# A change to a kernel

A Trainium2 kernel in raw Bass. Each change is traced through the code before it is run; then its result is given, and at the end why.

## The inputs

From the reference program:

~~~python
kernel_name = 'mk_sandwich_d2_jaxref_r8_7ec8b8'
~~~

The reference program's inputs, by name, type and shape:

~~~text
L0_attn_x: float32 [16, 256, 128]
L0_attn_in_proj_w: float32 [128, 512]
L0_attn_conv_w: float32 [256, 4]
L0_attn_conv_b: float32 [256]
L0_attn_x_proj_w: float32 [256, 40]
L0_attn_dt_proj_w: float32 [8, 256]
L0_attn_dt_proj_b: float32 [256]
L0_attn_A_log: float32 [256, 16]
L0_attn_D_param: float32 [256]
L0_attn_out_proj_w: float32 [256, 128]
L0_ffn_wq: float32 [128, 128]
L0_ffn_bq: float32 [128]
L0_ffn_wk: float32 [128, 128]
L0_ffn_bk: float32 [128]
L0_ffn_wv: float32 [128, 128]
L0_ffn_bv: float32 [128]
L0_ffn_wo: float32 [128, 128]
L0_ffn_bo: float32 [128]
L0_ffn_ln1_g: float32 [128]
L0_ffn_ln1_b: float32 [128]
L0_ffn_ln2_g: float32 [128]
L0_ffn_ln2_b: float32 [128]
L0_ffn_wr: float32 [128, 8]
L0_ffn_w1: float32 [8, 128, 512]
L0_ffn_b1: float32 [8, 512]
L0_ffn_w2: float32 [8, 512, 128]
L0_ffn_b2: float32 [8, 128]
L1_attn_W_qkv: float32 [128, 384]
L1_attn_b_qkv: float32 [384]
L1_attn_W_out: float32 [128, 128]
L1_attn_b_out: float32 [128]
L1_ffn_wqkv: float32 [2, 128, 1536]
L1_ffn_q_scale: float32 [2, 64]
L1_ffn_k_scale: float32 [2, 64]
L1_ffn_wo: float32 [2, 512, 128]
L1_ffn_ln_g: float32 [2, 128]
L1_ffn_ln_b: float32 [2, 128]
L1_ffn_w1: float32 [2, 128, 682]
L1_ffn_b1: float32 [2, 682]
L1_ffn_w2: float32 [2, 341, 128]
L1_ffn_b2: float32 [2, 128]
~~~

## The kernel

This version passes the check below. Parts that the changes do not touch are left out, as marked.

~~~python
from contextlib import ExitStack
import numpy as np
import concourse.bass as bass
from concourse import mybir
F32 = mybir.dt.float32
BF16 = mybir.dt.bfloat16
ALU = mybir.AluOpType
ACT = mybir.ActivationFunctionType
AX = mybir.AxisListType
P = 128
NB, T, C = 16, 256, 128
NTOK = NB * T
EPS = 1e-5
def at_least(eng, sem, value):
    if not isinstance(value, int) or value > 0:
        eng.wait_ge(sem, value)
class Steps:
    def __init__(self, eng, sem, per=0):
        self.eng, self.sem, self.per, self.n, self.base = eng, sem, per, 0, 0
# ... lines 20 to 36 left out
    def sem(self, name):
        self.sems.append(self.ctx.enter_context(self.nc.semaphore(f"{self.tag}_{name}")))
        return self.sems[-1]
# ... lines 40 to 49 left out
def layout_mamba(a):
    xp = a["L0_attn_x_proj_w"].reshape(2, P, 40).transpose(1, 0, 2)
    bc = xp[:, :, 8:40]
    sel = np.zeros((96, 32, P), np.float32)
    for k in range(96):
        sel[k, k % 32] = 1.0
    return {
# ... lines 57 to 59 left out
        "xp_w": np.ascontiguousarray(np.concatenate([bc, bc, bc, xp[:, :, 0:8]], axis=2)),
# ... lines 61 to 64 left out
        "sel": sel.astype(mybir.dt.np(BF16)),
        "sel8": np.ascontiguousarray(sel[:, 0:8, :]).astype(mybir.dt.np(BF16)),
# ... lines 67 to 153 left out
            f"qk_scale_{n}": rows(row).reshape(P, 2, 2, 64),
            f"w1p_{n}": w1.reshape(P, 6, P),
            f"w2p_{n}": np.ascontiguousarray(w2.reshape(3, P, C).transpose(1, 0, 2)),
            f"b1p_{n}": np.ascontiguousarray(b1.reshape(6, P).T),
            f"b2_row_{n}": rows(a["L1_ffn_b2"][n]),
            f"ln_g_col_{n}": columns(a["L1_ffn_ln_g"][n]),
            f"ln_b_col_{n}": columns(a["L1_ffn_ln_b"][n]),
        }
    return out
def phase_mamba(nc, w, x_dram, x1_dram):
    NG, GT, NCH, SQ = 8, 512, 4, 2
    NS, H, KC = 16, 2, 4
    AHEAD, B_AHEAD = 2, 3
    xv = x_dram.rearrange("(g c p) n -> g p c n", c=NCH, p=P)
    ov = x1_dram.rearrange("(g c p) n -> g p c n", c=NCH, p=P)
    with ExitStack() as ctx:
        m = Arena(nc, ctx, "m")
        ident = m.sb("ident", [P, P])
        in_w = m.sb("in_w", [P, 512])
        convb = m.sb("convb", [P, 256, KC])
        conv_w = m.sb("conv_w", [P, KC, 256])
        conv_b = m.sb("conv_b", [P, H])
        xp_w = m.sb("xp_w", [P, H, 104])
        dt_w = m.sb("dt_w", [P, 256])
        dt_b = m.sb("dt_b", [P, H])
        a_neg = m.sb("a_neg", [P, H, NS])
        d_col = m.sb("d_col", [P, H])
        d_diag = m.sb("d_diag", [P, H, P])
        out_w = m.sb("out_w", [P, H, C])
        sel = m.sb("sel", [96, 32, P], BF16)
# ... lines 184 to 191 left out
        u = [m.sb(f"u{i}", [P, H, GT]) for i in range(2)]
        gz = [m.sb(f"gz{i}", [P, H, GT]) for i in range(2)]
        dt = [m.sb(f"dt{i}", [P, H, SQ, T]) for i in range(2)]
        dtu = [m.sb(f"dtu{i}", [P, H, GT]) for i in range(2)]
        bc = [m.sb(f"bc{i}", [96, GT], BF16) for i in range(2)]
        rest = m.sb("rest", [96, GT])
        mid = m.sb("mid", [96, GT], BF16)
        rest2 = m.sb("rest2", [96, GT])
        dtr = m.sb("dtr", [P, GT])
        e_abs = m.sb("e_abs", [P, H, GT])
        lnp = m.sb("lnp", [P, H, GT])
        da = [m.sb(f"da{i}", [P, H, SQ, T]) for i in range(4)]
        bsb = [m.sb(f"bsb{i}", [P, GT]) for i in range(4)]
        bu = [m.sb(f"bu{i}", [P, H, GT]) for i in range(4)]
        hs = [m.sb(f"hs{i}", [P, H, GT]) for i in range(2)]
        prod = [m.sb(f"prod{i}", [P, H, GT]) for i in range(2)]
        yg = m.sb("yg", [P, H, GT])
# ... lines 209 to 214 left out
        b_ps = [m.ps(f"b_ps{i}") for i in range(2)]
        c_ps = m.ps("c_ps")
        y_ps = [m.ps(f"y_ps{h}") for h in range(H)]
        pr = [m.ps(f"pr{i}") for i in range(2)]
        po = m.ps("po")
        w_in = m.sem("w_in")
        x_in = [m.sem(f"x_in{i}") for i in range(2)]
        x1_out = [m.sem(f"x1_out{i}") for i in range(2)]
        pre_step, post_step, act_step = m.sem("pre_step"), m.sem("post_step"), m.sem("act_step")
        w_ready, a_exp = m.sem("w_ready"), m.sem("a_exp")
        var_ready, rstd_ready, xn_ready = m.sem("var_ready"), m.sem("rstd_ready"), m.sem("xn_ready")
# ... lines 226 to 232 stand in the diff
        NW = 11
        with nc.Block() as block:
            @block.sync
            def _(sp):
                for dst, src in ((ident[:, :], w["ident"]), (in_w[:, :], w["L0_attn_in_proj_w"]),
                                 (convb[:, :, :].rearrange("p d k -> p (d k)"), w["conv_rep"]),
                                 (conv_b[:, :], w["conv_b_col"]),
                                 (xp_w[:, :, :], w["xp_w"]), (dt_w[96:104, :], w["L0_attn_dt_proj_w"]),
                                 (dt_b[:, :], w["dt_b_col"]), (a_neg[:, :, :], w["A_col"]),
                                 (d_col[:, :], w["D_col"]), (out_w[:, :, :], w["out_w"]),
                                 (sel[:, :, :], w["sel"])):
# ... lines 244 to 257 left out
                    sp.wait_ge(x1_out[p], 16 * NG // 2)
            @block.gpsimd
            def _(pool):
                pool.wait_ge(w_ready, 1)
                def pre_rstd(g):
                    pool.wait_ge(var_ready, g + 1)
                    nc.gpsimd.tensor_tensor(rstd[:, :], ve[:, :], mhalf[:, :], ALU.pow).then_inc(rstd_ready, 1)
                def post_rstd(g):
                    pool.wait_ge(ovar_ready, g + 1)
# ... lines 267 to 286 stand in the diff
                    body(2 * k + 2, 0)
                body(NG - 1, 1, last=True)
                post_rstd(NG - 1)
            @block.tensor
            def _(pe):
                pe.wait_ge(w_ready, 1)
                def transposes(g, p):
                    pe.wait_ge(xn_ready, g + 1)
                    at_least(pe, dt_rd, 2 * g - 1)
# ... lines 296 to 314 left out
                def project(g, p):
                    pe.wait_ge(u_sb, 4 * g + 3)
                    for h in range(H):
                        last = pe.matmul(pr[1][0:104, :], xp_w[:, h, :], u[p][:, h, :], start=(h == 0), stop=(h == 1))
                    last.then_inc(bc_mm, 1)
                def step_size(g, p, h):
                    if h == 0:
                        pe.wait_ge(u_sb, 4 * g + 4)
                        pe.wait_ge(bc_hi, 2 * g + 2)
                    else:
                        pe.wait_ge(rest_rd, g + 1)
# ... lines 326 to 336 stand in the diff
                    pe.matmul(c_ps[:, :], sel[:, NS + s, :], bc[p][:, :], start=True, stop=True).then_inc(cc_mm, 1)
                def add_state(g, p, s):
                    n = g * NS + s
                    pe.wait_ge(prod_rd, n + 1)
                    if s == 0:
                        at_least(pe, yg_rd, g)
                    for h in range(H):
                        last = pe.matmul(y_ps[h][:, :], ident[:, :], prod[s % 2][:, h, :], start=(s == 0), stop=False)
                    last.then_inc(y_acc, 1)
                def add_skip(g, p):
                    for h in range(H):
                        last = pe.matmul(y_ps[h][:, :], d_diag[:, h, :], u[p][:, h, :], start=False, stop=True)
                    last.then_inc(y_mm, 1)
                def out_proj(g):
                    pe.wait_ge(yg_rd, g + 1)
                    at_least(pe, on_rd, g)
                    for c in range(NCH):
                        for h in range(H):
                            last = pe.matmul(po[:, c * P:(c + 1) * P], yg[:, h, c * P:(c + 1) * P], out_w[:, h, :],
                                             start=(h == 0), stop=(h == 1))
# ... lines 357 to 367 stand in the diff
                            out_proj(g - 1)
                        if not last:
                            if s == 2:
                                transposes(g + 1, 1 - p)
                            if 3 <= s < 7:
                                inner(g + 1, 1 - p, (s - 3) // 2, range(KC // 2) if s % 2 else range(KC // 2, KC))
                            if s == 7:
                                inner(g + 1, 1 - p, 2)
                                inner(g + 1, 1 - p, 3)
                            if s == 8:
                                project(g + 1, 1 - p)
                            if s == 9:
                                step_size(g + 1, 1 - p, 0)
                                step_size(g + 1, 1 - p, 1)
                    add_state(g, p, NS - 1)
                    add_skip(g, p)
                transposes(0, 0)
                for j in range(4):
                    inner(0, 0, j)
# ... lines 387 to 394 stand in the diff
                    body(2 * k + 2, 0)
                for k in range(0, 1):
                    turns(k)
                with pe.Fori(1, NG // 2 - 1) as k:
                    turns(k)
                body(NG - 1, 1, last=True)
                out_proj(NG - 1)
            @block.scalar
            def _(act):
# ... lines 404 to 406 left out
                def copy_xT(g):
# ... lines 408 to 410 left out
                    nc.scalar.copy(xnT[:, :, KC - 1:], pool_view).then_inc(xT_sb, 1)
# ... lines 412 to 422 left out
                def bc_high(g, p):
                    act.wait_ge(bc_mm, g + 1)
                    at_least(act, cc_mm, NS * (g - 1))
                    nc.scalar.copy(bc[p][:, :], pr[1][0:96, :]).then_inc(bc_hi, 1)
                    at_least(act, dt_mm, 2 * g)
                    nc.scalar.copy(dtr[96:104, :], pr[1][96:104, :]).then_inc(bc_hi, 1)
                def softplus(g, p):
                    own.turn(g)
                    for h in range(H):
                        act.wait_ge(dt_mm, 2 * g + h + 1)
                        own.mark(nc.scalar.activation(e_abs[:, h, :], pr[h][:, :], ACT.Abs, bias=dt_b[:, h:h + 1]))
                    own.settle()
                    own.mark(nc.scalar.activation(e_abs[:, :, :], e_abs[:, :, :], ACT.Exp, scale=-1.0))
                    own.settle()
# ... lines 437 to 451 stand in the diff
                    for s in range(NS):
                        if s + B_AHEAD < NS:
                            b_copy(g, p, s + B_AHEAD)
                        elif not last:
                            b_copy(g + 1, 1 - p, s + B_AHEAD - NS)
                        for h in range(H):
                            if s + AHEAD < NS:
                                decay(g, p, s + AHEAD, h)
                            elif not last:
                                decay(g + 1, 1 - p, s + AHEAD - NS, h)
# ... lines 462 to 477 left out
                for s in range(B_AHEAD):
                    b_copy(0, 0, s)
                for s in range(AHEAD):
                    for h in range(H):
# ... lines 482 to 488 left out
            def _(dve):
# ... lines 490 to 493 left out
                for i in range(4):
                    dve.memset(da[i][:, :, :, 0:1], 0.0)
# ... lines 496 to 499 left out
                for h in range(H):
# ... lines 501 to 503 left out
                def pre_stats(g, p, n):
                    pre_own.turn(g)
                    dve.wait_ge(x_in[p], n)
                    for c in range(NCH):
                        pre_own.mark(dve.bn_stats(stat[:, c, :], xt[:, g, c, :]))
                    pre_own.settle(apart=True)
                    for c in range(NCH):
                        pre_own.mark(dve.bn_aggr(mv[:, c, :], stat[:, c, :]))
                    pre_own.settle()
                    dve.tensor_scalar(ve[:, :], mv[:, :, 1], EPS, None, ALU.add).then_inc(var_ready, 1)
                def pre_norm(g, p):
                    dve.wait_ge(rstd_ready, g + 1)
                    at_least(dve, xT_ps, g)
                    for c in range(NCH):
                        last = dve.tensor_scalar(xn[:, c, :], xt[:, g, c, :], mv[:, c, 0:1], rstd[:, c:c + 1],
                                                 ALU.subtract, ALU.mult)
                    last.then_inc(xn_ready, 1)
                def split(g, p):
                    dve.wait_ge(bc_hi, 2 * g + 2)
                    dve.tensor_tensor(rest[:, :], pr[1][0:96, :], bc[p][:, :], ALU.subtract).then_inc(rest_rd, 1)
                    dve.wait_ge(rest_rd, g + 1)
                    pre_own.mark(dve.tensor_copy(bc[p][32:64, :], rest[32:64, :]))
                    pre_own.mark(dve.tensor_copy(mid[64:96, :], rest[64:96, :]))
                    pre_own.settle()
                    pre_own.mark(dve.tensor_tensor(rest2[64:96, :], rest[64:96, :], mid[64:96, :], ALU.subtract))
                    pre_own.settle()
                    dve.tensor_copy(bc[p][64:96, :], rest2[64:96, :]).then_inc(bc_rd, 1)
                def step_size(g, p, h):
                    dve.wait_ge(ln_sb, g + 1)
                    flat = dt[p][:, h, :, :].rearrange("p q t -> p (q t)")
                    if h == 0:
                        at_least(dve, da_rd, 2 * NS * (g - 1))
                    pre_own.mark(dve.tensor_scalar(flat, pr[h][:, :], dt_b[:, h:h + 1], 0.0, ALU.add, ALU.max))
                    pre_own.settle()
# ... lines 538 to 558 stand in the diff
                def gate(g, p):
                    dve.wait_ge(y_mm, g + 1)
                    at_least(dve, out_mm, g)
                    dve.tensor_tensor(yg[:, 0, :], y_ps[0][:, :], gz[p][:, 0, :], ALU.mult)
                    dve.tensor_tensor(yg[:, 1, :], y_ps[1][:, :], gz[p][:, 1, :], ALU.mult).then_inc(yg_rd, 1)
                def post_stats(g):
                    post_own.turn(g)
                    dve.wait_ge(out_mm, g + 1)
                    for c in range(NCH):
# ... lines 568 to 571 left out
                    post_own.settle()
                    dve.tensor_scalar(ove[:, :], omv[:, :, 1], EPS, None, ALU.add).then_inc(ovar_ready, 1)
                def post_add(g, p, n):
                    dve.wait_ge(orstd_ready, g + 1)
                    for c in range(NCH):
                        ins = dve.tensor_scalar(on[:, c, :], po[:, c * P:(c + 1) * P], omv[:, c, 0:1],
                                                orstd[:, c:c + 1], ALU.subtract, ALU.mult)
                    post_own.mark(ins)
                    post_own.settle()
# ... lines 581 to 615 stand in the diff
                    body(2 * k + 2, 0)
                for k in range(0, 1):
                    turns(k)
                with dve.Fori(1, NG // 2 - 1) as k:
                    turns(k)
                body(NG - 1, 1, last=True)
                gate(NG - 1, 1)
                post_stats(NG - 1)
                post_add(NG - 1, 1, 16 * (NG // 2 - 1))
        m.clear_semaphores()
def phase_attention(nc, w, x1_dram, xa_dram, h2T_dram, logit_dram):
    NH, HD, G, J, HP = 16, 8, 4, 4, 32
    NCH = T // P
    PIECES, LEAD = 4, 6
    MBANK = (1, 1, 1, 0)
    with ExitStack() as ctx:
# ... lines 632 to 638 left out
        g1, b1, g2, b2 = (m.sb(n, [P, 1]) for n in ("g1", "b1", "g2", "b2"))
# ... lines 640 to 648 left out
        v = [m.sb(f"v{i}", [P, NCH, NH, HP]) for i in range(2)]
# ... lines 650 to 652 left out
        rsum = m.sb("rsum", [P, NCH, NH])
        o = m.sb("o", [P, NCH, NH, HD])
# ... lines 655 to 684 left out
        with nc.Block() as block:
            @block.sync
            def _(sp):
# ... lines 688 to 690 left out
                loads = ((ident, "ident"), (wq, "wq_pad"), (wk, "wk_pad"), (bq, "bq_pad"), (bk, "bk_pad"),
                         (wv, "L0_ffn_wv"), (wo, "L0_ffn_wo"), (bv, "bv_row"), (bo, "bo_row"), (wr, "L0_ffn_wr"),
                         (g1, "ln1_g_col"), (b1, "ln1_b_col"), (g2, "ln2_g_col"), (b2, "ln2_b_col"))
# ... lines 694 to 731 left out
            def _(pe):
# ... lines 733 to 842 left out
                def body(b, p, first=False, last=0):
                    q = 1 - p
                    for t in range(8):
                        def between():
                            if t > 0:
                                weigh(b, p, t - 1)
                            elif not first:
# ... lines 850 to 852 left out
                        elif last < 2:
# ... lines 854 to 886 left out
                        if t == 6:
                            if not first:
                                if last < 1:
                                    pe.wait_ge(hT_sb, b + 3)
                                elif last < 2:
# ... lines 892 to 933 left out
            def _(act):
# ... lines 935 to 949 left out
                def heads_out(b):
                    act.wait_ge(pv_mm, 8 * (b + 1))
                    at_least(act, oq_mm, b)
                    for h in range(2):
                        nc.scalar.copy(oT[:, 2 * h:2 * h + 2, :], o_ps[:, 2 * h:2 * h + 2, :]).then_inc(oT_sb, 1)
                def out_copy(b):
                    act.wait_ge(o2_mm, b + 1)
                    at_least(act, wo_mm, b)
                    nc.scalar.copy(oT2[:, :], flat[0][:, 0:T]).then_inc(o2_sb, 1)
                def h2_affine(b, p, stored):
# ... lines 960 to 962 left out
                    nc.scalar.activation(h2T[p][:, :], flat[1][:, 0:T], ACT.Identity, bias=b2[:, 0:1],
# ... lines 964 to 998 left out
            def _(dve):
# ... lines 1000 to 1006 left out
                s = float(HD) ** -0.5
# ... lines 1008 to 1010 left out
                for i in range(2):
                    ins = dve.memset(v[i][:, :, :, HD:HD + 1], 1.0)
# ... lines 1013 to 1041 left out
                def k_bias(b, p):
                    dve.wait_ge(k_mm, b + 1)
                    at_least(dve, s2_mm, 8 * (b - 1))
                    dve.tensor_tensor(kT[p][:, :, :], ms[:, :, :], bk[:, :].unsqueeze(2).to_broadcast([P, G, T]), ALU.add).then_inc(k_sb, 1)
                def v_bias(b, p):
                    dve.wait_ge(v_mm, b + 1)
                    at_least(dve, pv_mm, 8 * (b - 1))
                    src = flat[0][:, 0:T].rearrange("p (c h d) -> p c h d", c=NCH, h=NH)
                    for c in range(NCH):
                        ins = dve.tensor_tensor(v[p][:, c, :, 0:HD], src[:, c, :, :],
                                                bv[:, :].rearrange("p (h d) -> p h d", h=NH), ALU.add)
                    ins.then_inc(v_sb, 1)
                def row_max(b, t):
# ... lines 1055 to 1057 left out
                    dst = mpad[:, c, g, :].rearrange("p (j r) -> p j r", r=HP)[:, :, HD]
# ... lines 1059 to 1062 left out
                def normalise(b):
# ... lines 1064 to 1066 left out
                    for c in range(NCH):
                        src = flat[c].rearrange("p (h r) -> p h r", r=HP)
                        out.mark(dve.reciprocal(rsum[:, c, :], src[:, :, HD]))
                    out.settle()
                    for c in range(NCH):
                        src = flat[c].rearrange("p (h r) -> p h r", r=HP)
                        ins = dve.tensor_tensor(o[:, c, :, :], src[:, :, 0:HD],
                                                rsum[:, c, :].unsqueeze(2).to_broadcast([P, NH, HD]), ALU.mult)
                    ins.then_inc(o_rd, 1)
                def residual(b, p, stored):
# ... lines 1077 to 1079 left out
                    out.mark(dve.tensor_tensor(ob[:, :, :], src, bo[:, :].unsqueeze(1).to_broadcast([P, NCH, C]), ALU.add))
# ... lines 1081 to 1102 left out
                def body(b, p, first=False, last=0):
                    q = 1 - p
                    for t in range(8):
# ... lines 1106 to 1134 left out
                        elif last < 2:
# ... lines 1136 to 1169 left out
def phase_experts(nc, w, x1_dram, xa_dram, h2T_dram, logit_dram, x2_dram):
    NE, FD, NF, CAP = 8, 512, 4, NTOK // 4
    NG, GT, NCH = 8, 512, 4
# ... lines 1173 to 1175 left out
    hv = h2T_dram.rearrange("p (g t) -> g p t", t=GT)
    with ExitStack() as ctx:
# ... lines 1178 to 1186 left out
        b2 = m.sb("b2", [NE, C])
        sel = m.sb("sel", [96, NE, P], BF16)
# ... lines 1189 to 1199 left out
        rest, mid, rest2 = m.sb("rest", [96, GT]), m.sb("mid", [96, GT], BF16), m.sb("rest2", [96, GT])
        hg = [m.sb(f"hg{i}", [P, GT]) for i in range(2)]
        xg = [m.sb(f"xg{i}", [P, NCH, C]) for i in range(2)]
        ag = [m.sb(f"ag{i}", [P, NCH, C]) for i in range(2)]
        hr = [m.sb(f"hr{i}", [P, NF, GT]) for i in range(2)]
        gb = [m.sb(f"gb{i}", [P, GT]) for i in range(2)]
        yw = m.sb("yw", [P, GT])
        acc = [m.sb(f"acc{i}", [P, GT]) for i in range(2)]
# ... lines 1208 to 1225 left out
        with nc.Block() as block:
            @block.sync
            def _(sp):
                sp.dma_start(lg[:, :, :], logit_dram).then_inc(l_in, 16)
                for dst, name in ((ident, "ident"), (upto, "upto"), (ones, "ones"), (order, "order"),
                                  (fresh, "fresh"), (w1, "w1"), (w2, "w2"), (b1, "b1"), (b2, "L0_ffn_b2"), (sel, "sel8")):
# ... lines 1232 to 1254 left out
            def _(pe):
# ... lines 1256 to 1278 left out
                def gates(g, e):
                    n = g * NE + e
                    at_least(pe, gb_sb, n)
                    pe.matmul(gb_ps[:, :], sel[:, e, :], gs[:, bass.ds(g * GT, GT)], start=True, stop=True).then_inc(gb_mm, 1)
# ... lines 1283 to 1293 left out
                def bias(g):
                    at_least(pe, r_rd, g - 1)
                    pe.matmul(ms[:, :], b2[:, :], gT[:, bass.ds(g * GT, GT)], start=True, stop=True).then_inc(b2_mm, 1)
# ... lines 1297 to 1301 left out
                def body(g, p, first=False):
                    for e in range(NE):
# ... lines 1304 to 1306 left out
                        for f in range(NF):
# ... lines 1308 to 1310 left out
                            elif not first:
# ... lines 1312 to 1324 left out
            def _(act):
                act.wait_ge(top_d, 1)
                nc.scalar.activation(pb[:, :, :], lg2[:, :, :], ACT.Exp).then_inc(pb_e, 1)
                for g in range(NG):
                    act.wait_ge(gT_mm, g + 1)
                    nc.scalar.copy(gs[:, g * GT:(g + 1) * GT], h_ps[g % 2][0:96, :]).then_inc(gT_sb, 1)
                    nc.scalar.copy(gT[:, g * GT:(g + 1) * GT], h_ps[g % 2][0:NE, :]).then_inc(gT_cp, 1)
# ... lines 1332 to 1337 left out
                def gate_copy(g, e):
# ... lines 1339 to 1341 left out
                    nc.scalar.copy(gb[e % 2][:, :], gb_ps[:, :]).then_inc(gb_sb, 1)
# ... lines 1343 to 1351 left out
            def _(dve):
# ... lines 1353 to 1356 left out
                def wide(a):
                    return a.unsqueeze(2).to_broadcast([P, NC, NE])
# ... lines 1359 to 1368 left out
                def choose(src, k):
                    do(dve.tensor_reduce(top[:, :], src[:, :, :], AX.X, ALU.max))
                    do(dve.tensor_tensor(val[:, :, :], src[:, :, :], wide(top[:, :]), ALU.is_equal))
                    do(dve.tensor_tensor(val[:, :, :], val[:, :, :], order[:, :].unsqueeze(1).to_broadcast([P, NC, NE]), ALU.mult))
# ... lines 1373 to 1387 left out
                do(dve.tensor_tensor(tot[:, 1, :, :], tot[:, 1, :, :],
                                     run[:, 0, :, NC - 1:NC].to_broadcast([P, NE, NC]), ALU.add))
# ... lines 1390 to 1403 left out
                for g in range(NG):
                    cols = slice(g * GT, (g + 1) * GT)
# ... lines 1406 to 1455 left out
                def body(g, p, first=False):
                    for e in range(NE):
# ... lines 1458 to 1460 left out
                        elif not first:
# ... lines 1462 to 1481 left out
WTOK = HOP * (NWIN - 1) + WIN
def phase_windows(nc, w, x2_dram, x3_dram, r_dram):
    NT, TAIL, HD = 18, WTOK - P, 8
    NG, SQ, NCH = NB // 2, 2, 4
# ... lines 1486 to 1488 left out
    with ExitStack() as ctx:
# ... lines 1490 to 1504 left out
        on, oT = m.sb("on", [P, SQ * NWIN, WIN]), m.sb("oT", [P, 4, SQ * NWIN, HD])
# ... lines 1506 to 1531 left out
        with nc.Block() as block:
# ... lines 1533 to 1655 left out
            def _(act):
                def copy_x(k):
                    for i, tiles in enumerate(banks(k)):
                        act.wait_ge(xT_mm, 2 * k + i + 1)
                        if tiles[0] >= NB:
                            ins = nc.scalar.copy(xT[:, :, P:WTOK], t_ps[i][:, 0:2 * P].rearrange("p (b t) -> p b t", t=TAIL))
                        else:
                            ins = nc.scalar.copy(xT[:, tiles[0]:tiles[-1] + 1, 0:P],
# ... lines 1664 to 1686 left out
            def _(dve):
# ... lines 1688 to 1691 left out
                scale = float(HD) ** -0.5
# ... lines 1693 to 1710 left out
                def bias(b):
                    dve.wait_ge(qk_mm, b + 1)
                    dve.tensor_tensor(qk[:, b, :, :], s_ps[b % 4][:, :].rearrange("p (i n) -> p i n", i=2),
                                      bqk[:, :].unsqueeze(1).to_broadcast([P, 2, 2 * C]), ALU.add).then_inc(qk_sb, 1)
                def shift(g):
                    dve.wait_ge(s_mm, g + 1)
                    at_least(dve, ex_rd, g)
                    dve.tensor_tensor(sc[:, :, :].rearrange("p (i j) t -> p i (j t)", i=4), s_all[:, :, 0:P],
                                      off[:, :].unsqueeze(1).to_broadcast([P, 4, P]), ALU.add).then_inc(sc_rd, 1)
# ... lines 1720 to 1722 left out
                    dve.tensor_tensor(sc[:, :, :], sc[:, :, :], nb[:, :].unsqueeze(2).to_broadcast([P, 4 * SQ * 2, WIN]),
# ... lines 1724 to 1732 left out
                def divide(g):
# ... lines 1734 to 1736 left out
                    dve.tensor_tensor(on[:, :, :], o_ps[:, :].rearrange("p (k t) -> p k t", t=WIN),
                                      ri[:, :, :, :].rearrange("p s i l -> p (s i l)").unsqueeze(2).to_broadcast([P, SQ * NWIN, WIN]),
# ... lines 1739 to 1754 left out
                def take(g):
                    dve.wait_ge(y_mm, g + 1)
                    at_least(dve, yn_rd, g)
                    dve.tensor_tensor(y[:, :, :], y_ps[:, :].rearrange("p (c n) -> p c n", c=NCH),
                                      bo[:, :].unsqueeze(1).to_broadcast([P, NCH, C]), ALU.add).then_inc(y_rd, 1)
# ... lines 1760 to 1796 left out
def phase_local_attention(nc, w, layer, r_dram, out_dram):
    NH, HD, NP, NCH = 8, 64, 4, 2
    INNER = NH * HD
# ... lines 1800 to 1803 left out
    with ExitStack() as ctx:
# ... lines 1805 to 1809 left out
        tab = m.sb("tab", [P, NCH, 2, 2, HD])
        scale_row = m.sb("scale_row", [P, 2, 2, HD])
        mhalf = m.sb("mhalf", [P, 2 * NH])
        rt = [m.sb(f"rt{i}", [P, NCH, C]) for i in range(4)]
        hT = m.sb("hT", [P, T + 1])
        sq = m.sb("sq", [P, 2, NH, HD])
        ss, rinv = m.sb("ss", [P, 2 * NH]), m.sb("rinv", [P, 2 * NH])
        qs = [m.sb(f"qs{i}", [P, NCH, NH]) for i in range(2)]
        c1, c2, c3 = (m.sb(n, [P, 2, NH, HD]) for n in ("c1", "c2", "c3"))
        kn = m.sb("kn", [P, NH, HD])
# ... lines 1820 to 1837 left out
        rink_rd = m.sem("rink_rd")
        rT_mm, hT_sb, qk_mm, sq_rd, ss_rd, rinv_rd, qs_rd = (m.sem(n) for n in ("rT_mm", "hT_sb", "qk_mm", "sq_rd", "ss_rd", "rinv_rd", "qs_rd"))
        c12_rd, c3_rd, kn_rd, qkT_mm, qkT_sb, v_mm, v_sb = (m.sem(n) for n in ("c12_rd", "c3_rd", "kn_rd", "qkT_mm", "qkT_sb", "v_mm", "v_sb"))
# ... lines 1841 to 1843 left out
        with nc.Block() as block:
# ... lines 1845 to 1858 left out
                with sp.Fori(0, NB // 4 - 1) as k:
                    for i in range(4):
                        turn(4 * k + i, i, i % 2)
                for i in range(4):
                    turn(NB - 4 + i, i, i % 2, more=False)
                for p in range(2):
                    sp.wait_ge(r_out[p], 16 * NB // 2)
            @block.gpsimd
            def _(pool):
# ... lines 1868 to 1877 stand in the diff
                with pool.Fori(1, NB) as b:
                    for c in range(NCH):
                        rotate(b, c)
            @block.tensor
            def _(pe):
                pe.wait_ge(w_rd, 1)
                def transpose_r(b, i, after_v):
                    pe.wait_ge(r_in[i], 4 * (b - i) + 16)
                    at_least(pe, v_sb, after_v)
# ... lines 1887 to 1900 left out
                def transpose_qk(b, c):
                    n = NCH * b + c
                    pe.wait_ge(kn_rd, n + 1)
                    for j in range(NP):
                        pe.transpose(qk_ps[:, 0, j * P:(j + 1) * P],
                                     c3[:, 0, 2 * j:2 * j + 2, :].rearrange("p h d -> p (h d)"), ident[:, :])
                    for j in range(NP):
                        last = pe.transpose(qk_ps[:, 1, j * P:(j + 1) * P],
                                            kn[:, 2 * j:2 * j + 2, :].rearrange("p h d -> p (h d)"), ident[:, :])
                    last.then_inc(qkT_mm, 1)
                def scores(b, p, u):
# ... lines 1912 to 1916 left out
                    k0 = 0 if c == 0 else P - HD
# ... lines 1918 to 1934 left out
                def weigh(b, p, u):
# ... lines 1936 to 1942 left out
                    for h in range(2):
                        dst = o_ps[h * HD:(h + 1) * HD, j * P:(j + 1) * P]
                        cols = slice((2 * j + h) * HD, (2 * j + h + 1) * HD)
# ... lines 1946 to 1955 left out
                def lagged(b, p, u, lag, first, do):
                    if u >= lag:
                        do(b, p, u - lag)
                    elif not first:
                        do(b - 1, 1 - p, u - lag + U)
                def body(b, p, i, first=False, last=0):
                    for u in range(U):
# ... lines 1963 to 1985 left out
                        if u == 7:
                            if last == 0:
                                pe.wait_ge(hT_sb, 2 * (b + 3))
                            elif last == 1:
# ... lines 1990 to 2018 left out
            def _(act):
                def shift(b):
                    act.wait_ge(rT_mm, b + 1)
                    at_least(act, v_mm, NCH * b)
                    nc.scalar.copy(hT[0:HD, 0:T], a_ps[0:HD, 0:T]).then_inc(hT_sb, 1)
                    nc.scalar.copy(hT[HD:P, 1:T + 1], a_ps[HD:P, 0:T]).then_inc(hT_sb, 1)
                def square(b, c):
                    n = NCH * b + c
                    act.wait_ge(c12_rd, n + 1)
# ... lines 2028 to 2030 left out
                def v_copy(b, p, c):
# ... lines 2032 to 2035 left out
                    nc.scalar.copy(v[p][:, c, :], a_ps[:, :]).then_inc(v_sb, 1)
                def qk_copy(b, p, c):
                    n = NCH * b + c
                    act.wait_ge(qkT_mm, n + 1)
# ... lines 2040 to 2042 left out
                    for h in range(2):
                        rows_ = slice(h * HD, (h + 1) * HD)
                        nc.scalar.copy(kT[p][rows_, h, :, cols],
                                       qk_ps[rows_, 1, :].rearrange("p (j t) -> p j t", j=NP)).then_inc(qkT_sb, 1)
                    nc.scalar.copy(qT[p][:, :, cols], qk_ps[:, 0, :].rearrange("p (j t) -> p j t", j=NP)).then_inc(qkT_sb, 1)
# ... lines 2048 to 2058 left out
                def p_copy(b, u):
# ... lines 2060 to 2064 left out
                    nc.scalar.copy(pT[u % 2][:, 0:k, :], t_ps[u % 2][:, 0:k * P].rearrange("p (h t) -> p h t", h=k)).then_inc(pT_sb, 1)
                def o_copy(b, c):
# ... lines 2067 to 2069 left out
                    nc.scalar.copy(oT[c][:, :, :], o_ps[:, :].rearrange("p (j t) -> p j t", j=NP)).then_inc(oT_sb, 1)
                def body(b, p, first=False, last=0):
                    q = 1 - p
                    for u in range(U):
                        if u >= 2:
                            p_copy(b, u - 2)
                        elif not first:
# ... lines 2077 to 2113 left out
            def _(dve):
# ... lines 2115 to 2117 left out
                for i in range(2):
                    dve.memset(kT[i][:, :, :, :], 0.0)
                    dve.memset(pn[i][:, :, 0:HD], 0.0)
# ... lines 2121 to 2124 left out
                dve.wait_ge(w_rd, 1)
                def rotary(b, c):
                    n = NCH * b + c
                    dve.wait_ge(qk_mm, n + 1)
                    at_least(dve, c3_rd, n)
                    x = qk_ps[:, :, :].rearrange("p i (h d) -> p i h d", h=NH)
                    def table(i, d0, d1):
                        return tab[:, c, :, i, d0:d1].unsqueeze(2).to_broadcast([P, 2, NH, d1 - d0])
                    hf = HD // 2
# ... lines 2134 to 2151 stand in the diff
                    at_least(dve, rinv_rd, n)
                    dve.tensor_reduce(ss[:, :], sq[:, :, :, :].rearrange("p i h d -> p (i h) d"), AX.X, ALU.add).then_inc(ss_s, 1)
                    dve.wait_ge(ss_s, n + 1)
                    dve.tensor_scalar(ss[:, :], ss[:, :], 1e-24, None, ALU.max).then_inc(ss_rd, 1)
                def q_scale(b, p, c):
                    n = NCH * b + c
                    dve.wait_ge(rinv_rd, n + 1)
                    if c == 0:
                        at_least(dve, ex_rd, 2 * U * (b - 1))
                    dve.tensor_scalar(qs[p][:, c, :], rinv[:, 0:NH], 8.0, None, ALU.mult).then_inc(qs_rd, 1)
# ... lines 2162 to 2192 left out
                def body(b, p, i, first=False, last=0):
                    q = 1 - p
                    for u in range(U):
                        maxima(b, p, u)
                        if u > 0:
                            divide(b, u - 1)
                        elif not first:
                            divide(b - 1, U - 1)
                        if u == 0 and not first:
                            residual(b - 1, q, (i - 1) % 4, 0)
                        if u == 3 and not first:
                            residual(b - 1, q, (i - 1) % 4, 1)
# ... lines 2205 to 2221 stand in the diff
                def turns(k):
                    for i in range(4):
                        body(4 * k + 2 + i, i % 2, (i + 2) % 4)
                for k in range(0, 1):
                    turns(k)
                with dve.Fori(1, NB // 4 - 1) as k:
                    turns(k)
                body(NB - 2, 0, 2, last=1)
                body(NB - 1, 1, 3, last=2)
# ... lines 2231 to 2234 left out
def phase_local_ffn(nc, w, layer, r_dram, out_dram, x_dram=None):
    NG, NCH, GT, NF = 8, 4, 512, 3
# ... lines 2237 to 2241 left out
    with ExitStack() as ctx:
# ... lines 2243 to 2245 left out
        b1, b2 = m.sb("b1", [P, 2 * NF]), m.sb("b2", [P, C])
# ... lines 2247 to 2253 left out
        hT = [m.sb(f"hT{i}", [P, GT]) for i in range(2)]
        gl = [m.sb(f"gl{i}", [P, NF, GT]) for i in range(2)]
        hid = [m.sb(f"hid{i}", [P, NF, GT]) for i in range(2)]
# ... lines 2257 to 2271 left out
        with nc.Block() as block:
            @block.sync
            def _(sp):
# ... lines 2275 to 2280 left out
                for dst, src in ((ident, w["ident"]), (down, w["down"]), (carry, w["carry"]), (w1, wv_("w1p")),
                                 (w2, wv_("w2p")), (b1, wv_("b1p")), (b2, wv_("b2_row")), (lg, wv_("ln_g_col")),
# ... lines 2283 to 2364 left out
            def _(act):
                act.wait_ge(w_rd, 1)
                def gather(g, p):
                    act.wait_ge(sh_mm, g + 1)
                    at_least(act, hn_rd, g)
                    nc.scalar.copy(h[:, :, HC:], sh_ps[:, 0:NCH * HC].rearrange("p (c n) -> p c n", c=NCH)).then_inc(h_rd, 1)
                    nc.scalar.copy(h[:, :, 0:HC], rt[:, g, :, 0:HC]).then_inc(h_rd, 1)
# ... lines 2372 to 2397 left out
            def _(dve):
# ... lines 2399 to 2424 left out
                def finish(g, p):
                    end.turn(g)
                    dve.wait_ge(o_mm, g + 1)
                    dve.tensor_tensor(ob[:, :, :], o_ps[:, :].rearrange("p (c n) -> p c n", c=NCH),
                                      b2[:, :].unsqueeze(1).to_broadcast([P, NCH, C]), ALU.add).then_inc(ob_rd, 1)
# ... lines 2430 to 2501 left out
~~~

## The check

Each version is built for the chip and then run in the instruction-level simulator with its race detector on. The run must end, and the outputs must be finite and agree with the reference within bounds. A version can fail by a data race, a semaphore race, a deadlock, NaN or inf, wrong values, a read of memory that it has not written, or a refusal by the build. The simulator fills memory that was never written with NaN and refuses most reads of bytes that still belong to an earlier tile.

## Change 1, to the kernel above

~~~diff
--- before.py
+++ after.py
@@ -226,7 +226,8 @@
         xT_ps, xT_sb, u_mm, u_sb = m.sem("xT_ps"), m.sem("xT_sb"), m.sem("u_mm"), m.sem("u_sb")
         bc_mm, bc_hi, rest_rd, bc_rd = m.sem("bc_mm"), m.sem("bc_hi"), m.sem("rest_rd"), m.sem("bc_rd")
         dt_mm, ln_sb, dt_rd, dtu_rd = m.sem("dt_mm"), m.sem("ln_sb"), m.sem("dt_rd"), m.sem("dtu_rd")
-        bb_mm, cc_mm, b_sb, da_rd = m.sem("bb_mm"), m.sem("cc_mm"), m.sem("b_sb"), m.sem("da_rd")
+        be_mm, bo_mm, cc_mm, b_sb, da_rd = m.sem("be_mm"), m.sem("bo_mm"), m.sem("cc_mm"), m.sem("b_sb"), m.sem("da_rd")
+        bue_rd = m.sem("bue_rd")
         bu_rd, scanned, prod_rd, y_acc = m.sem("bu_rd"), m.sem("scanned"), m.sem("prod_rd"), m.sem("y_acc")
         y_mm, yg_rd, out_mm = m.sem("y_mm"), m.sem("yg_rd"), m.sem("out_mm")
         ovar_ready, orstd_ready, on_rd = m.sem("ovar_ready"), m.sem("orstd_ready"), m.sem("on_rd")
@@ -267,20 +268,23 @@
                     nc.gpsimd.tensor_tensor(orstd[:, :], ove[:, :], mhalf[:, :], ALU.pow).then_inc(orstd_ready, 1)
                 def step(g, p, s):
                     n = g * NS + s
-                    if s == 0:
+                    if s == 1:
                         pool.wait_ge(dtu_rd, g + 1)
-                    pool.wait_ge(b_sb, n + 1)
-                    at_least(pool, scanned, 2 * n - 6)
-                    b2 = bsb[s % 4][:, :].unsqueeze(1).to_broadcast([P, H, GT])
+                    pool.wait_ge(b_sb, (NS // 2) * g + s // 2 + 1)
+                    at_least(pool, scanned, n - 1)
+                    b2 = bsb[s // 2 % 4][:, :].unsqueeze(1).to_broadcast([P, H, GT])
                     nc.gpsimd.tensor_tensor(bu[s % 4][:, :, :], dtu[p][:, :, :], b2, ALU.mult).then_inc(bu_rd, 1)
                 def body(g, p, first=False, last=False):
-                    for s in range(NS):
+                    for s in range(3, NS, 2):
                         step(g, p, s)
-                        if s == 1 and not last:
+                        if s == 3 and not last:
                             pre_rstd(g + 1)
-                        if s == 5 and not first:
+                        if s == 7 and not first:
                             post_rstd(g - 1)
+                    if not last:
+                        step(g + 1, 1 - p, 1)
                 pre_rstd(0)
+                step(0, 0, 1)
                 body(0, 0, first=True)
                 with pool.Fori(0, NG // 2 - 1) as k:
                     body(2 * k + 1, 1)
@@ -326,11 +330,15 @@
                     pe.matmul(pr[h][:, :], dt_w[96:104, h * P:(h + 1) * P], dtr[96:104, :],
                               start=True, stop=True).then_inc(dt_mm, 1)
                 def b_row(g, p, s):
-                    n = g * NS + s
+                    i = (NS // 2) * g + s // 2
                     if s == 0:
                         pe.wait_ge(bc_rd, g + 1)
-                    at_least(pe, b_sb, n - 1)
-                    pe.matmul(b_ps[s % 2][:, :], sel[:, s, :], bc[p][:, :], start=True, stop=True).then_inc(bb_mm, 1)
+                    if s % 2 == 0:
+                        at_least(pe, bue_rd, i)
+                        pe.matmul(b_ps[0][:, :], sel[:, s, :], bc[p][:, :], start=True, stop=True).then_inc(be_mm, 1)
+                    else:
+                        at_least(pe, b_sb, i)
+                        pe.matmul(b_ps[1][:, :], sel[:, s, :], bc[p][:, :], start=True, stop=True).then_inc(bo_mm, 1)
                 def c_row(g, p, s):
                     n = g * NS + s
                     at_least(pe, prod_rd, n)
@@ -357,11 +365,11 @@
                     last.then_inc(out_mm, 1)
                 def body(g, p, first=False, last=False):
                     for s in range(NS):
+                        c_row(g, p, s)
                         if s + B_AHEAD + 1 < NS:
                             b_row(g, p, s + B_AHEAD + 1)
                         elif not last:
                             b_row(g + 1, 1 - p, s + B_AHEAD + 1 - NS)
-                        c_row(g, p, s)
                         if s > 0:
                             add_state(g, p, s - 1)
                         if s == 3 and not first:
@@ -387,8 +395,9 @@
                 project(0, 0)
                 step_size(0, 0, 0)
                 step_size(0, 0, 1)
-                for s in range(B_AHEAD + 1):
+                for s in range(2):
                     b_row(0, 0, s)
+                b_row(0, 0, 2)
                 body(0, 0, first=True)
                 def turns(k):
                     body(2 * k + 1, 1)
@@ -437,15 +446,16 @@
                     at_least(act, dt_rd, 2 * g)
                     nc.scalar.activation(lnp[:, :, :], e_abs[:, :, :], ACT.Ln, bias=1.0).then_inc(ln_sb, 1)
                 def b_copy(g, p, s):
-                    n = g * NS + s
-                    act.wait_ge(bb_mm, n + 1)
-                    at_least(act, bu_rd, n - 3)
-                    nc.scalar.copy(bsb[s % 4][:, :], b_ps[s % 2][:, :]).then_inc(b_sb, 1)
+                    if s % 2 == 1:
+                        i = (NS // 2) * g + s // 2
+                        act.wait_ge(bo_mm, i + 1)
+                        at_least(act, bu_rd, i - 3)
+                        nc.scalar.copy(bsb[s // 2 % 4][:, :], b_ps[1][:, :]).then_inc(b_sb, 1)
                 def decay(g, p, s, h):
                     n = g * NS + s
                     if s == 0:
                         act.wait_ge(dt_rd, 2 * g + h + 1)
-                    at_least(act, scanned, 2 * n + h - 7)
+                    at_least(act, scanned, n - 3)
                     nc.scalar.activation(da[s % 4][:, h, :, 1:], dt[p][:, h, :, 1:], ACT.Exp,
                                          scale=a_neg[:, h, s:s + 1]).then_inc(da_rd, 1)
                 def body(g, p, first=False, last=False):
@@ -538,21 +548,31 @@
                     dve.tensor_tensor(flat, flat, lnp[:, h, :], ALU.add).then_inc(dt_rd, 1)
                     if h == 1:
                         dve.wait_ge(dt_rd, 2 * g + 2)
-                        at_least(dve, bu_rd, NS * (g - 1))
+                        at_least(dve, bu_rd, NS // 2 * (g - 1))
                         dve.tensor_tensor(dtu[p][:, :, :], dt[p][:, :, :, :].rearrange("p h q t -> p h (q t)"),
                                           u[p][:, :, :], ALU.mult).then_inc(dtu_rd, 1)
-                def scan(g, p, s, h):
+                def drive(g, p, s):
                     n = g * NS + s
-                    dve.wait_ge(da_rd, 2 * n + h + 1)
-                    if h == 0:
-                        dve.wait_ge(bu_rd, n + 1)
-                        at_least(dve, prod_rd, n - 1)
-                    dve.tensor_tensor_scan(hs[s % 2][:, h, :], da[s % 4][:, h, :, :].rearrange("p q t -> p (q t)"),
-                                           bu[s % 4][:, h, :], 0.0, ALU.mult, ALU.add).then_inc(scanned, 1)
+                    i = (NS // 2) * g + s // 2
+                    dve.wait_ge(be_mm, i + 1)
+                    if s == 0:
+                        dve.wait_ge(dtu_rd, g + 1)
+                    at_least(dve, scanned, n - 3)
+                    b2 = b_ps[0][:, :].unsqueeze(1).to_broadcast([P, H, GT])
+                    dve.tensor_tensor(bu[s % 4][:, :, :], dtu[p][:, :, :], b2, ALU.mult).then_inc(bue_rd, 1)
+                def scan(g, p, s):
+                    n = g * NS + s
+                    i = (NS // 2) * g + s // 2
+                    dve.wait_ge(da_rd, 2 * n + 2)
+                    dve.wait_ge(bu_rd if s % 2 else bue_rd, i + 1)
+                    at_least(dve, prod_rd, n - 1)
+                    dve.tensor_tensor_scan(hs[s % 2][:, :, :].rearrange("p h t -> p (h t)"),
+                                           da[s % 4][:, :, :, :].rearrange("p h q t -> p (h q t)"),
+                                           bu[s % 4][:, :, :].rearrange("p h t -> p (h t)"), 0.0, ALU.mult, ALU.add).then_inc(scanned, 1)
                 def times_c(g, p, s):
                     n = g * NS + s
                     dve.wait_ge(cc_mm, n + 1)
-                    dve.wait_ge(scanned, 2 * n + 2)
+                    dve.wait_ge(scanned, n + 1)
                     at_least(dve, y_acc, n - 1)
                     c2 = c_ps[:, :].unsqueeze(1).to_broadcast([P, H, GT])
                     dve.tensor_tensor(prod[s % 2][:, :, :], hs[s % 2][:, :, :], c2, ALU.mult).then_inc(prod_rd, 1)
@@ -581,35 +601,38 @@
                     at_least(dve, x1_out[p], n)
                     dve.tensor_tensor(xo[p][:, :, :], on[:, :, :], xt[:, g, :, :], ALU.add).then_inc(on_rd, 1)
                 def body(g, p, first=False, last=False):
-                    for s in range(NS):
-                        scan(g, p, s, 0)
-                        scan(g, p, s, 1)
-                        if s > 0:
-                            times_c(g, p, s - 1)
+                    for k in range(NS // 2):
+                        if not last:
+                            if k == 0:
+                                pre_stats(g + 1, 1 - p, 8 * (g + 1 - (1 - p)) + 16)
+                            if k == 1:
+                                pre_norm(g + 1, 1 - p)
+                            if k == 5:
+                                split(g + 1, 1 - p)
+                            if k == 6:
+                                step_size(g + 1, 1 - p, 0)
+                                step_size(g + 1, 1 - p, 1)
                         if not first:
-                            if s == 1:
+                            if k == 1:
                                 gate(g - 1, 1 - p)
-                            if s == 4:
+                            if k == 3:
                                 post_stats(g - 1)
-                            if s == 5:
+                            if k == 4:
                                 post_add(g - 1, 1 - p, 8 * (g - 1 - (1 - p)))
-                        if not last:
-                            if s == 0:
-                                pre_stats(g + 1, 1 - p, 8 * (g + 1 - (1 - p)) + 16)
-                            if s == 1:
-                                pre_norm(g + 1, 1 - p)
-                            if s == 9:
-                                split(g + 1, 1 - p)
-                            if s == 11:
-                                step_size(g + 1, 1 - p, 0)
-                            if s == 12:
-                                step_size(g + 1, 1 - p, 1)
-                    times_c(g, p, NS - 1)
+                        scan(g, p, 2 * k)
+                        scan(g, p, 2 * k + 1)
+                        times_c(g, p, 2 * k)
+                        if 2 * k + 2 < NS:
+                            drive(g, p, 2 * k + 2)
+                        elif not last:
+                            drive(g + 1, 1 - p, 0)
+                        times_c(g, p, 2 * k + 1)
                 pre_stats(0, 0, 16)
                 pre_norm(0, 0)
                 split(0, 0)
                 step_size(0, 0, 0)
                 step_size(0, 0, 1)
+                drive(0, 0, 0)
                 body(0, 0, first=True)
                 def turns(k):
                     body(2 * k + 1, 1)
@@ -1868,10 +1891,16 @@
                 pool.wait_ge(w_rd, 1)
                 def rotate(b, c):
                     n = NCH * b + c
+                    pool.wait_ge(c12_rd, n + 1)
+                    at_least(pool, qkT_mm, n)
+                    nc.gpsimd.tensor_tensor(c3[:, :, :, :], c1[:, :, :, :], c2[:, :, :, :], ALU.add).then_inc(c3_rd, 1)
                     pool.wait_ge(ss_rd, n + 1)
                     at_least(pool, qs_rd, n)
-                    at_least(pool, kn_rd, n)
                     nc.gpsimd.tensor_tensor(rinv[:, NH:], ss[:, NH:], mhalf[:, NH:], ALU.pow).then_inc(rink_rd, 1)
+                    pool.wait_ge(c3_rd, n + 1)
+                    pool.wait_ge(rink_rd, n + 1)
+                    nc.gpsimd.tensor_tensor(kn[:, :, :], c3[:, 1, :, :], rinv[:, NH:].unsqueeze(2).to_broadcast([P, NH, HD]),
+                                            ALU.mult).then_inc(kn_rd, 1)
                     nc.gpsimd.tensor_tensor(rinv[:, :NH], ss[:, :NH], mhalf[:, :NH], ALU.pow).then_inc(rinv_rd, 1)
                 for c in range(NCH):
                     rotate(0, c)
@@ -2134,18 +2163,6 @@
                     dve.tensor_tensor(c1[:, :, :, :], x, table(0, 0, HD), ALU.mult)
                     dve.tensor_tensor(c2[:, :, :, 0:hf], x[:, :, :, hf:HD], table(1, 0, hf), ALU.mult)
                     dve.tensor_tensor(c2[:, :, :, hf:HD], x[:, :, :, 0:hf], table(1, hf, HD), ALU.mult).then_inc(c12_rd, 1)
-                def join(b, c):
-                    n = NCH * b + c
-                    dve.wait_ge(c12_rd, n + 1)
-                    at_least(dve, kn_rd, n)
-                    at_least(dve, qkT_mm, n)
-                    dve.tensor_tensor(c3[:, :, :, :], c1[:, :, :, :], c2[:, :, :, :], ALU.add).then_inc(c3_rd, 1)
-                def k_norm(b, c):
-                    n = NCH * b + c
-                    dve.wait_ge(c3_rd, n + 1)
-                    dve.wait_ge(rink_rd, n + 1)
-                    dve.tensor_tensor(kn[:, :, :], c3[:, 1, :, :], rinv[:, NH:].unsqueeze(2).to_broadcast([P, NH, HD]),
-                                      ALU.mult).then_inc(kn_rd, 1)
                 def square_sums(b, c):
                     n = NCH * b + c
                     dve.wait_ge(sq_rd, n + 1)
@@ -2205,17 +2222,12 @@
                         if u in (0, 4) and last < 2:
                             rotary(b + 1, u // 4)
                         if u in (1, 5) and last < 2:
-                            join(b + 1, u // 4)
                             square_sums(b + 1, u // 4)
-                        if u in (2, 6) and last < 2:
-                            k_norm(b + 1, u // 4)
                         if u in (3, 7) and last < 2:
                             q_scale(b + 1, q, u // 4)
                 for c in range(NCH):
                     rotary(0, c)
-                    join(0, c)
                     square_sums(0, c)
-                    k_norm(0, c)
                     q_scale(0, 0, c)
                 body(0, 0, 0, first=True)
                 body(1, 1, 1)
~~~

### Trace

1. The hunks, in order.
 - Semaphores: `bb_mm` becomes `be_mm` and `bo_mm`, and `bue_rd` is added.
 - Pool `step`: only odd s; reads `bsb[s // 2 % 4]`, counts `b_sb`, `bu_rd` and `scanned` anew. Pool `body`: s = 3, 5, ..., 15, then step 1 of the next group.
 - PE `b_row`: even rows into `b_ps[0]`, odd rows into `b_ps[1]`. PE `body`: `c_row` moves before `b_row`. PE preamble: rows `range(2)` and then row 2.
 - ACT `b_copy`: odd rows only. `decay`: `scanned` threshold now n - 3.
 - DVE: the `dtu` guard is halved; new `drive`; one `scan` over both halves; new `body` in pairs of steps.
 - Local attention: `join` and `k_norm` move from DVE into Pool's `rotate`, touching `c3`, `kn` and `rinv`.

2. Semaphore names. Every removed `bb_mm` wait sat in `b_copy`, which now waits `bo_mm`; `drive` waits `be_mm`. `bue_rd` is incremented by `drive` only and `bu_rd` by Pool only. Each has a single incrementing engine.

3. Pool `step`. For n = 1, i = 0: it waits `dtu_rd` 1 and `b_sb` 1, and `at_least(pool, scanned, 0)` emits nothing. For n = 5 (slot 1), the last reader of slot 1 is scan 1, which needs `scanned` >= 2; the wait asks for 4, which is stricter. For n = 3 it asks for `scanned` >= 2, that is scans 0 and 1. Neither scan depends on step 3, so no cycle starts here. The GpSimd operands `dtu` and `bsb` are SBUF, so no PSUM is touched.

4. PE `b_row`, steady state. Row 6: i = 3, waits `bue_rd` >= 3, so drives 0, 2 and 4 have read `b_ps[0]`. Row 7: i = 3, waits `b_sb` >= 3, so the copies of rows 1, 3 and 5 are done. These counts hold provided every row of group 0 is issued once, in order.

5. Which rows does PE issue in group 0? The printed constant is `AHEAD, B_AHEAD = 2, 3`, and the diff leaves it alone. The old preamble was `for s in range(B_AHEAD + 1):`, rows 0, 1, 2, 3. The new preamble is `for s in range(2):` followed by `b_row(0, 0, 2)`, rows 0, 1, 2. The body still issues `b_row(g, p, s + B_AHEAD + 1)`: at s = 0 that is row 4, at s = 1 row 5, at s = 2 row 6. Is row 3 of group 0 issued anywhere else? The wrap branch `b_row(g + 1, 1 - p, s + B_AHEAD + 1 - NS)` gives rows 0 to 3 at s = 12 to 15, but only of group g + 1. Row 3 of group 0 is therefore missing.

6. Following the missing row. After row 1, `bo_mm` = 1. ACT's preamble `for s in range(B_AHEAD): b_copy(0, 0, s)` does work only for s = 1: i = 0, `bo_mm` >= 1, and `b_sb` becomes 1. In ACT `body` at s = 0 comes `b_copy(0, 0, 3)`: i = 1, `act.wait_ge(bo_mm, 2)`. The next odd row on PE is row 5, at s = 1: i = 2, `at_least(pe, b_sb, 2)`. The value 2 of `b_sb` comes only from the copy of row 3. ACT waits for PE's second odd row, and PE waits for ACT's second copy. Neither can move.

7. Could PE stop earlier, or another engine release it? PE row 2 waits `bue_rd` >= 1, which `drive(0, 0, 0)` gives after `be_mm` 1 and `dtu_rd` 1. At s = 0, `c_row` 0 issues and row 4 waits `bue_rd` >= 2, drive 2. DVE at k = 0 needs `scan` 0 with `da_rd` 2 and `scan` 1 with `da_rd` 4; the ACT preamble `for s in range(AHEAD)` appears to issue those two steps of decay, though its inner lines are left out. Then `times_c` 0 and drive 2 can run. So PE reaches row 5 at best and stops there. Only ACT's `b_copy` increments `b_sb`, and only odd rows increment `bo_mm`, so no other engine frees them.

8. The others also stop. Pool `step(0, 0, 3)` waits `b_sb` >= 2, so `pre_rstd(1)` behind it never runs. DVE at k = 1 calls `pre_norm(1, 0)`, which waits `rstd_ready` 2, and stops too. ACT, PE, Pool and DVE are all held in group 0.

9. Remaining places, the scan. Does one flat scan over h, q, t leak state from half to half? `dve.memset(da[i][:, :, :, 0:1], 0.0)` zeroes the first decay of every (h, q) run and `decay` writes `1:` only, so the state restarts there. `da_rd` >= 2n + 2 covers both halves. `decay` for n needs scan n - 4, `scanned` >= n - 3, which is exact.

10. `drive` operands. `dtu` is SBUF and `b_ps[0]` is PSUM, so there is one PSUM tensor input, as the Trainium skill's PSUM page allows. The bank's next write waits on `bue_rd`, raised by the reading instruction. The `dtu` guard `NS // 2 * (g - 1)` equals all odd steps through group g - 2; the even readers are DVE's own drives, and `scan` on DVE has waited for their `bue_rd`.

11. Later groups of `b_row`. Row 0 of group 1 at PE s = 12: i = 8, `bue_rd` >= 8, the eight drives of group 0, the last being 14, issued at DVE k = 6 after `times_c` 12, whose `c_row` now precedes. That order is sound, but it is never reached.

12. `rotate`. `c3` waits `c12_rd` n + 1 and `qkT_mm` n, which covers PE's reads of the previous `c3` and `kn`. `kn` waits `c3_rd` and `rink_rd` at n + 1, a completion wait between Pool instructions. `c1` and `c2` are rewritten by `rotary` after `at_least(dve, c3_rd, n)`. This part holds on the printed lines.

13. Weighing. The certain fault, on every schedule, is the missing row 3 of group 0, which leaves `bo_mm` at 1 and `b_sb` at 1. No wrong data is consumed before the stop, since each wait simply stays unmet, and no race was found ahead of it. The forecast is a run that never ends.

Verdict before the run: it deadlocks (chance of passing: 3 in 100).

### Result

The version deadlocked.

~~~text
DeadlockException: Deadlock detected!
simulate(): machine quiescent with 35 timeline(s) still parked — deadlock:
  core 0 I-138: parked on SemWait { wait: SyncWait { sync_type: semaphore, id: 128, ant_name: Some("m_b_sb"), wait_mode: sem_ge_imm, wait_value: Some(2), wait_reg: None }, receive_overhead_ns: 8 }
  core 0 I-1440: parked on SemWait { wait: SyncWait { sync_type: semaphore, id: 126, ant_name: Some("m_bo_mm"), wait_mode: sem_ge_imm, wait_value: Some(2), wait_reg: None }, receive_overhead_ns: 8 }
  core 0 I-2122: parked on SemWait { wait: SyncWait { sync_type: semaphore, id: 111, ant_name: Some("m_rstd_ready"), wait_mode: sem_ge_imm, wait_value: Some(2), wait_reg: None }, receive_overhead_ns: 11 }
  core 0 I-21315: parked on SemWait { wait: SyncWait { sync_type: semaphore, id: 140, ant_name: Some("m_on_rd"), wait_mode: sem_ge_reg, wait_value: None, wait_reg: Some("SP_tmp_109") }, receive_overhead_ns: 0 }
[cut]
~~~

## Trying a fix

Steps 5 and 6 found this fault: the preamble omits row 3 of group 0. The message agrees: `m_bo_mm` parks at 2 in `b_copy`, `m_b_sb` at 2, and `m_rstd_ready` at 2 as step 8 foresaw. A repair must issue row 3 once, after row 2.

~~~diff
--- before.py
+++ after.py
@@ -399,4 +399,5 @@
                     b_row(0, 0, s)
                 b_row(0, 0, 2)
+                b_row(0, 0, 3)
                 body(0, 0, first=True)
                 def turns(k):
~~~

Row 3 waits only for `b_sb` 1, the copy of row 1, then raises `bo_mm` to 2; ACT copies it and rows 5, 7 and later follow at their intended counts. The remaining risk is a fault the deadlock hid: the left-out ACT body may place `bc_high` or `softplus` badly for the new DVE order, or `rotate` may show a race. The printed counts are consistent, so a pass is expected. Chance of passing: 86 in 100.

The patched version passed the check.

The run confirms that the patched version ends with right values and no race that the check sees; it was not run on a chip. The patch cures the fault: row 3 now sits between row 2 and the body's row 4. It gives up no part of the change. The sentence above that row 3 must come after row 2 is stricter than the code: the two rows use different banks and semaphores, and row 3 need only be issued once, after row 1 and before row 5. The loop `for s in range(2):` could be mended instead, back to `range(B_AHEAD + 1)`, if the separate line `b_row(0, 0, 2)` is removed with it, since row 2 would otherwise be issued twice. The scan, `drive` and `rotate` hunks passed only together, which does not prove each alone.

## Why change 1 failed

The deciding rule is the code's: a wait needs an increment that can be reached, and the counts in `b_row` and `b_copy` assume that every row of group 0 is issued once. Before the change, the preamble's `range(B_AHEAD + 1)` ended where the body's `s + B_AHEAD + 1` began. On a chip (not run) the same waits stay unmet; the Trainium skill's hang guide lists unsatisfiable semaphore waits as a cause of hangs.

The trace in hindsight. Step 5 decided it by listing PE's rows across the preamble and the body; step 6 followed the gap to the cycle. On recount, one detail is false: step 8 writes `pre_norm(1, 0)`, but in `body(0, 0, first=True)` the call `pre_norm(g + 1, 1 - p)` is `pre_norm(1, 1)`; the wait that it names depends only on g, so the step's conclusion stands.

Step 7 rested partly on left-out decay lines of ACT's preamble. DVE parked at `rstd_ready` 2 shows that it got through the first pair of steps, as that step supposed.

Steps 9, 10 and 12 named no second fault. The patched version keeps those lines, so the simulator accepts them; that settles nothing about the chip. Step 11's order for row 0 of group 1 at s = 12 is kept too, and the patched version reaches it.

To carry over. When a change rewrites a pipeline's preamble with literal counts while its body still uses a lookahead constant, list the indices that preamble and body issue together and check that they join without a gap, before trusting the semaphore counts built on them.
